# A change to a kernel

A Trainium2 kernel in raw Bass. Each change is traced through the code before it is run; then its result is given, and at the end why.

## The inputs

The reference program's inputs, by name, type and shape:

~~~text
L0_attn_a_hidden_states: float32 [2, 1024, 512]
L0_attn_a_Wq: float32 [512, 512]
L0_attn_a_Wc: float32 [512, 64]
L0_attn_a_Wk: float32 [64, 512]
L0_attn_a_Wv: float32 [64, 512]
L0_attn_a_Wo: float32 [512, 512]
L0_attn_b_w_attn: float32 [512, 1536]
L0_attn_b_b_attn: float32 [1536]
L0_attn_b_w_proj: float32 [512, 512]
L0_attn_b_b_proj: float32 [512]
L0_ffn_lora_A: float32 [8, 16, 512]
L0_ffn_lora_B: float32 [8, 512, 16]
L0_ffn_W: float32 [512, 512]
L0_ffn_bias: float32 [512]
L0_ffn_lora_weights: float32 [8]
~~~

## The kernel

This version passes the check below. Parts that the changes do not touch are left out, as marked.

~~~python
from contextlib import ExitStack
import itertools
import numpy as np
import concourse.bass as bass
from concourse import mybir
ALU = mybir.AluOpType
ACT = mybir.ActivationFunctionType
AX = mybir.AxisListType
BF16 = mybir.dt.bfloat16
F32 = mybir.dt.float32
F32R = mybir.dt.float32r
P = 128
B, S, D = 2, 1024, 512
# ... lines 14 to 18 left out
CHUNK = 512
NC = T // CHUNK
TPC = CHUNK // P
KC = D // P
# ... lines 23 to 29 left out
NEG = -1e30
# ... lines 31 to 37 left out
PAIR = 2
ROW_TILE = P // PAIR
# ... lines 40 to 113 left out
class Early:
    def __init__(self, nc, ctx, tag, causal, consts, ready, ps_m, rows, stores, pieces_early):
        self.pieces, self.stores = pieces_early, stores
        attention_plan(self, nc, ctx, tag, causal, consts, ready, ps_m, rows)
def attention_plan(early, nc, ctx, tag, causal, consts, ready, ps_m, rows_of_maxima):
# ... lines 119 to 122 left out
    for qh in range(2):
        last = (4 * (qh + 1)) if causal else 8
        for kt in range(last - (2 if causal else 0)):
            units.append((qh, [block(qh, kt)]))
        if causal:
            (_, _, _, at), (kt, off, n, _) = wide, narrow = block(qh, last - 2), block(qh, last - 1)
            units.append((qh, [wide, (kt, off, n, at - n)]))
    NU = len(units)
    pieces = []
    for qh in range(2):
        for pair in range(GH // PAIR):
            for qt in range(4 * qh, 4 * qh + 4):
                for half in range(2):
                    n = min(CHUNK, P * (qt + 1) - CHUNK * half) if causal else CHUNK
                    if n > 0:
                        pieces += [(pair, e, qt, half, n) for e in reversed(range(PAIR))]
    NPC = len(pieces)
    PPU = 4
    NPH = sum(qt < 4 for _, _, qt, _, _ in pieces)
    AHEAD = 48 if causal else 44
    columns = [sum(n for _, _, n, _ in blocks) for _, blocks in units]
    before_unit = [2 * round(NPC * sum(columns[:u]) / sum(columns) / 2) for u in range(NU + 1)]
    AT_ONCE = early.pieces == NPC
# ... lines 146 to 178 left out
    def sb(name, shape, dt):
        return ctx.enter_context(nc.sbuf_tensor(f"{tag}_{name}", shape, dt))
    def sem(name):
        return ctx.enter_context(nc.semaphore(f"{tag}_{name}"))
    slots = list(ready)
    mxp, negm, cparts, cturned = rows_of_maxima
    if causal:
        masks = sb("masks", [P, CHUNK + 2 * P + ROW_TILE], BF16)
        mask_of_query = masks[:, 0:CHUNK]
        mask_of_key = masks[:, CHUNK:CHUNK + 2 * P].rearrange("p (a n) -> p a n", a=2)
        half_ident = masks[:, CHUNK + 2 * P:]
# ... lines 190 to 200 left out
    def pool_maxima(pool):
        def split(columns):
            return columns.rearrange("p (e n) -> p e n", e=PAIR)
# ... lines 204 to 213 left out
    def sync_maxima(sp):
        def shift_rows(g, j, qh):
            sp.wait_ge(piece_taken, turned_item(g, qh) + 1)
            for tile in range(PAIR):
                row, n = ROW_TILE * tile + crow, TURNED // PAIR
                sp.dma_start(slots[j].q[row:row + SHIFT_ROWS, qh, :, :].rearrange("w n t -> w (n t)").rearrange(
# ... lines 220 to 224 left out
    def tensor_maxima(pe):
        def maxima(g, j, i):
            pair, e, qt, half, keys = pieces[i]
            if i == 0:
                if j >= READY:
                    pe.wait_ge(rows_set[j], SETS)
                    pe.wait_ge(first_loaded[j], K_LOAD)
                elif g:
                    slots[j].wait_loaded(pe)
                wait_past(pe, qk_loaded[j], loads(g) * LOAD - (K_LOAD if j >= READY else 0))
            wait_past(pe, piece_taken, item(g, i) + (1 - MXB))
            row = ROW_TILE * e
            q = slots[j].q[row:row + crow, qt // 4, pair, qt % 4 * P:(qt % 4 + 1) * P]
            k = slots[j].k[row:row + crow, pair, half * CHUNK:half * CHUNK + keys]
            pe.matmul(ps_m[:, bank_of(g, i), 0:keys], q, k, start=True, stop=True).then_inc(piece_ready, 1)
        def turn_maxima(g, qh):
            pe.wait_ge(parts_ready, g * 2 + (qh + 1))
            pe.wait_ge(piece_taken, turned_item(g, qh) + (1 - MXB))
            pe.matmul(ps_m[0:TURNED, turned_bank(g, qh), 0:P],
                      cparts[:, :, :, :].rearrange("p e w n -> p (e w n)").bitcast(F32),
                      consts["ident"][:, :], start=True, stop=True).then_inc(piece_ready, 1)
        def ahead(s, j, lo, hi):
            for x in range(lo, hi):
                past, i = divmod(x, NPC)
                g, slot = s + past, (j + past) % SLOTS
                if g < NG:
                    maxima(g, slot, i)
# ... lines 252 to 254 left out
    def vector_maxima(dve):
        def reduce_piece(g, i):
            pair, e, qt, half, keys = pieces[i]
# ... lines 258 to 284 left out
    def early_shares(parts):
        pairs = early.pieces // PAIR
        return [PAIR * (pairs * n // parts) for n in range(parts + 1)]
    def early_pool(pool):
        parts_of_maxima = pool_maxima(pool)
        for qh in range(2):
            if (NPH, NPC)[qh] <= early.pieces:
                parts_of_maxima(0, qh)
    def early_sync(sp):
        if causal:
            sp.dma_start(masks[:, :], consts["masks_d"]).then_inc(masks_loaded, 16)
    def early_shift(sp, qh):
        if AT_ONCE if qh else NPH + PPU <= early.pieces:
            sync_maxima(sp)(0, 0, qh)
    def early_tensor(pe):
        ahead, turn_maxima = tensor_maxima(pe)
        def pieces_from(lo, hi):
            if lo == 0:
                slots[0].wait_loaded(pe)
# ... lines 304 to 324 left out
    assert 0 < early.pieces <= min(AHEAD, NPC) and early.pieces % PAIR == 0
    early.shares, early.pool, early.sync, early.shift = early_shares, early_pool, early_sync, early_shift
    early.tensor, early.vector, early.banks = early_tensor, early_vector, ps_m
    def run(scale, q_d, k_d, v_d, o_d, z_d, alibi_d, ones_d, more, output, late, to_split, to_add):
        with ExitStack() as run_ctx:
            def sb(name, shape, dt):
                return run_ctx.enter_context(nc.sbuf_tensor(f"{tag}_{name}", shape, dt))
            def sem(name):
                return run_ctx.enter_context(nc.semaphore(f"{tag}_{name}"))
            slots.extend(more)
            for n in range(SLOTS - READY - len(more)):
                slots.append(Slot(sb(f"slot_qk{n}", [P, Slot.QK_WORDS], F32R),
# ... lines 337 to 339 left out
            ps_s = run_ctx.enter_context(nc.psum_tensor(f"{tag}_ps_s", [P, 4, CHUNK], F32))
# ... lines 341 to 354 left out
            def _(pool):
                early.stores.wait(pool, B)
                for g in range(READY, SLOTS):
                    slots[g].clear(pool, cleared[g])
                pool.wait_ge(cleared[READY], 1)
                slots[READY].load_k(pool, k_d, READY, alibi_d, first_loaded[READY])
                parts_of_maxima = pool_maxima(pool)
                if NPH > early.pieces:
                    parts_of_maxima(0, 0)
                if NPC > early.pieces:
                    parts_of_maxima(0, 1)
                for g in range(READY + 1, SLOTS):
# ... lines 367 to 369 left out
                    slots[g].load_k(pool, k_d, g, alibi_d, first_loaded[g])
# ... lines 371 to 392 left out
            def _(sp):
                shift_rows = sync_maxima(sp)
                def load(g, j):
                    slots[j].load_q(sp, q_d, g, qk_loaded[j])
                    slots[j].load_k(sp, k_d, g, alibi_d, qk_loaded[j])
                    slots[j].load_v(sp, v_d, g, v_loaded[j])
# ... lines 399 to 421 left out
                        load(s + (SLOTS - 1), (j + SLOTS - 1) % SLOTS)
                    store(s, 0)
                    if ahead:
                        shift_rows(s + 1, (j + 1) % SLOTS, 0)
                    store(s, 1)
                early.stores.wait(sp, B)
                def begin(g):
                    sp.wait_ge(cleared[g], 1)
                    slots[g].set_rows(sp, ones_d, rows_set[g])
                    slots[g].load_q(sp, q_d, g, qk_loaded[g])
                    slots[g].load_v(sp, v_d, g, v_loaded[g])
                if NPH + PPU > early.pieces:
                    shift_rows(0, 0, 0)
                begin(READY)
                for s in range(NG):
                    step(s, s % SLOTS, ahead=s + 1 < NG, loads=0 < s < NG - SLOTS + 1)
            @block.tensor
            def _(pe):
                ahead, _ = tensor_maxima(pe)
                def add_mask(to, mask, row):
                    tile = slice(row, row + ROW_TILE)
                    for half in range(2):
                        pe.matmul(to[:, half * ROW_TILE:(half + 1) * ROW_TILE], mask[tile, half, :],
                                  half_ident[tile, :], start=(half == 0), stop=False, skip_group_check=True)
                def scores(s, j, u, pair, e):
                    qh, blocks = units[u]
                    if u == first_of[qh] and pair == 0 and e == 0:
                        pe.wait_ge(shift_loaded, s * (2 * SHIFT) + SHIFT * (qh + 1))
                    if e == 0:
                        wait_past(pe, exp_done, s * NT + (2 * u + pair - 1))
                    row = ROW_TILE * e
                    to = ps_s[:, PAIR * pair + e, :]
                    for kt, off, n, at in blocks:
                        k = slots[j].k[row:row + rows, pair, kt * P:(kt + 1) * P]
                        q = slots[j].q[row:row + rows, qh, pair, off:off + n]
                        diagonal = causal and P * kt >= CHUNK * qh
                        if diagonal:
                            add_mask(to[:, at:at + P], mask_of_key, row)
                        mm = pe.matmul(to[:, at:at + n], k, q, start=not diagonal, stop=True, skip_group_check=diagonal)
                    if e == PAIR - 1:
                        mm.then_inc(score_ready, 1)
                def values(s, j, u, part):
                    qh, blocks = units[u]
                    (kt, off, n, at) = blocks[0]
                    if n == CHUNK:
                        ranges = [(kt, off + part * CHUNK // 2, CHUNK // 2, at + part * CHUNK // 2)]
                    else:
                        ranges = blocks if part else []
                    pe.wait_ge(exp_done, s * NT + (2 * u + 2))
                    if u == 0 and part == 0:
                        wait_past(pe, v_loaded[j], loads(s) * 16)
                    if u == first_of[qh] and part == 0:
                        wait_past(pe, out_copied, 2 * s + qh)
                    for kt, off, n, at in ranges:
                        last = part == 1 and u == last_of[qh] and (kt, off, n, at) == ranges[-1]
                        for h in range(GH):
                            mm = pe.matmul(ps_o[VW * h:VW * (h + 1), off:off + n],
                                           slots[j].v[:, kt, VW * h:VW * (h + 1)],
                                           p_sb[:, (2 * u + h // 2) % NP, h % 2, at:at + n],
                                           start=(u == first_of[qh] and part == 0), stop=last)
                    if part:
                        mm.then_inc(pv_done, 1)
                def values_behind(s, u, part):
                    if u:
                        values(s, s % SLOTS, u - 1, part)
                    elif s and not causal:
                        values(s - 1, (s - 1) % SLOTS, NU - 1, part)
                def half_unit(s, j, u, pair, lo, hi):
                    scores(s, j, u, pair, 0)
                    ahead(s, j, lo, min(lo + 1, hi))
                    scores(s, j, u, pair, 1)
                    ahead(s, j, min(lo + 1, hi), hi)
                def step(s, j):
                    for u in range(NU):
                        lo, hi = AHEAD + before_unit[u], AHEAD + before_unit[u + 1]
                        cut = lo + PAIR * ((hi - lo + PAIR) // (2 * PAIR))
                        half_unit(s, j, u, 0, lo, cut)
                        values_behind(s, u, 0)
                        half_unit(s, j, u, 1, cut, hi)
                        values_behind(s, u, 1)
# ... lines 502 to 513 stand in the diff
            def _(act):
                def copy_out(s, qh):
                    act.wait_ge(pv_done, s * NU + (last_of[qh] + 1))
                    wait_past(act, out_stored[qh], s * output.STORES)
                    act.activation(o_sb[:, qh, :], ps_o[:, :], ACT.Copy).then_inc(out_copied, 1)
                def step(s):
                    for u, (qh, blocks) in enumerate(units):
                        off = min(at for _, _, _, at in blocks)
                        wait_past(act, pv_done, s * NU + (u - 1))
                        for pair in range(2):
                            act.wait_ge(score_ready, s * NT + (2 * u + pair + 1))
                            act.activation(p_sb[:, (2 * u + pair) % NP, :, off:CHUNK],
                                           ps_s[:, 2 * pair:2 * pair + 2, off:CHUNK], ACT.Exp,
                                           scale=scale).then_inc(exp_done, 1)
                        if u == last_of[0] + 1:
                            copy_out(s, 0)
                        if u == 0 and s and not causal:
                            copy_out(s - 1, 1)
                    if causal or s == NG - 1:
                        copy_out(s, 1)
                early.stores.wait(act, B)
                for s in range(NG):
                    step(s)
            @block.vector
            def _(dve):
                ahead, _ = vector_maxima(dve)
                ahead(0, early.pieces, AHEAD)
                for s in range(NG):
                    ahead(s, AHEAD, AHEAD + NPC)
                    if s == NG - 3:
                        output.reciprocals(dve, 0)
                for c in range(2):
                    output.scale(dve, c)
                    if output.split:
                        output.low(dve, c)
    early.run = run
def bank_plan(tasks, last):
    place, uses = {}, [0] * BANKS
    for n, task in enumerate(tasks):
        in_turn = n if n < len(tasks) - last else n - (len(tasks) - last)
        bank = in_turn % (BANKS if n < len(tasks) - last else BANKS - EARLY_BANKS)
        place[task] = (bank, uses[bank], n)
        uses[bank] += 1
    return place, uses
EARLY_BANKS = 3
class Banks:
    def __init__(self, nc, ctx, tag, tasks, early=None, last=0):
        self.place, self.uses = bank_plan(tasks, last)
        self.done = 0
        assert len(self.place) == len(tasks)
        own = BANKS - (EARLY_BANKS if early else 0)
        ps = ctx.enter_context(nc.psum_tensor(f"{tag}_ps", [P, own, CHUNK], F32))
        self.ps = [ps[:, b, :] for b in range(own)]
        if early:
            self.ps += [early.banks[:, b, :] for b in range(EARLY_BANKS)]
        self.filled = ctx.enter_context(nc.semaphore(f"{tag}_filled"))
        self.drained = [ctx.enter_context(nc.semaphore(f"{tag}_drained{b}")) for b in range(BANKS)]
    def wait_left(self, pe):
        for b in range(BANKS - EARLY_BANKS, BANKS):
            pe.wait_ge(self.drained[b], self.uses[b])
    def out(self, task):
        return self.ps[self.place[task][0]]
    def wait_empty(self, pe, task):
        bank, before, _ = self.place[task]
        if before:
            pe.wait_ge(self.drained[bank], before)
    def wait_full(self, e, task):
        e.wait_ge(self.filled, self.place[task][2] + 1)
    def wait_drained(self, e, task):
        bank, before, _ = self.place[task]
        e.wait_ge(self.drained[bank], before + 1)
    def fill(self, task):
        assert self.place[task][2] == self.done, task
        self.done += 1
        return self.filled
    def drain(self, task):
        return self.drained[self.place[task][0]]
PARTS = 4
def store_parts(sp, q_d, k_d, c, i, parts, sem):
    b, half = c // 2, c % 2
# ... lines 594 to 613 left out
def split_products(pe, out, lhs, rhs, pieces, between=None, before_piece=None):
    steps = [(kc, a, b) for kc in range(pieces) for a, b in ((0, 0), (0, 1), (1, 0))]
# ... lines 616 to 622 left out
class Norm:
    def __init__(self, nc, ctx, tag, x_sb, consts, xn_memory=None):
        def sb(name, shape):
            return ctx.enter_context(nc.sbuf_tensor(f"{tag}_{name}", shape, F32))
        def sem(name):
            return ctx.enter_context(nc.semaphore(f"{tag}_{name}"))
        self.x_sb, self.minus_half = x_sb, consts["minus_half"]
# ... lines 630 to 639 left out
    def vector(self, dve, nth, c, turned=None):
        base = nth * 2 * TPC
        for t in range(TPC):
            dve.bn_stats(self.stats[:, t, :], self.x_sb[:, c * TPC + t, :]).then_inc(self.steps, 1)
# ... lines 644 to 651 left out
        for t in range(TPC):
            dve.tensor_scalar(self.xn[:, t, :], self.x_sb[:, c * TPC + t, :], self.mv[:, t, 0:1],
# ... lines 654 to 667 left out
def project_a(nc, env, first, early):
    x_sb, w, consts = env["x_sb"], env["w"], env["consts"]
# ... lines 670 to 672 left out
    for c in range(NC):
# ... lines 674 to 676 left out
        order += [("rotated", c, m) for m in range(KC)]
        order += turn_tasks[c + 1] if c + 1 < NC else []
        order += [("q", c, 1), ("q", c, 2), ("rotated", c, KC), ("rotated", c, KC + 1), ("q", c, 3),
                  ("rotated", c, KC + 2), ("rotated", c, KC + 3)]
# ... lines 681 to 688 left out
    with ExitStack() as ctx:
        def sb(name, shape, dt=F32):
            return ctx.enter_context(nc.sbuf_tensor(f"pa_{name}", shape, dt))
        def sem(name):
            return ctx.enter_context(nc.semaphore(f"pa_{name}"))
        banks = Banks(nc, ctx, "pa", order, early, len(order) - order.index(("latent", NC - 1)))
        norm = Norm(nc, ctx, "pa", x_sb, consts, env["ffn_xn"])
# ... lines 696 to 699 left out
        xnt = sb("xnt", [P, 2, KC, CHUNK], F32R)
        xnt_low = sb("xnt_low", [P, 2, KC, CHUNK], F32R)
        wq_high, wq_low = sb("wq_high", [P, KC, D], F32R), env["wq_low"]
# ... lines 703 to 729 left out
        def _(sp):
            for name in ("ident", "minus_half"):
                sp.dma_start(consts[name][:, :], env["ins"][name]).then_inc(consts_loaded, 16)
            for c in range(NC):
                sp.dma_start(x_sb[:, c * TPC:(c + 1) * TPC, :],
# ... lines 735 to 751 left out
            late = [
# ... lines 753 to 755 left out
                (env["ones"], env["ins"]["ones"]),
                (env["alibi"], env["ins"]["alibi"]),
# ... lines 758 to 778 left out
                            sp.wait_ge(late_loaded, 16 * (len(late) + 1))
                        for share in (2 * i, 2 * i + 1):
                            if share < PT:
                                first.load_share(sp, share, 0, env["qa_d"], env["ka_d"], env["va_d"], None, env["ones"])
                    if c == 0 and i == 0:
                        for dst, src in late:
                            sp.dma_start(dst, src).then_inc(late_loaded, 16)
                        sp.dma_start(w["bqk"][:, :], env["b_attn"][0:2 * D].rearrange("(m p) -> p m", p=P),
                                     allow_slow_non_contiguous=True).then_inc(late_loaded, 16)
            sp.wait_ge(late_loaded, 16 * (len(late) + 1))
        @block.tensor
        def _(pe):
            ident = consts["ident"]
            early_maxima, _ = early.tensor(pe)
            pe.wait_ge(consts_loaded, CONSTS)
            pe.wait_ge(lora_loaded, 16 * (KC + 2))
            for ot in range(KC):
                mm = pe.transpose(banks.out("loraB")[:, ot * P:(ot + 1) * P], lora_b[:, ot, :], ident[:, :])
            mm.then_inc(banks.fill("loraB"), 1)
            banks.wait_drained(pe, "loraB")
            pe.wait_ge(w_loaded, 16)
            for kc in range(KC):
                out = banks.out(("fold", kc))
                for ot in range(KC):
                    pe.matmul(out[:, ot * P:(ot + 1) * P], w_raw[:, ot, kc * P:(kc + 1) * P], ident[:, :],
                              start=(ot == 0), stop=False, skip_group_check=True)
                mm = pe.matmul(out, lora_a[:, kc * P:(kc + 1) * P], lora_bt[:, :], start=False, stop=True,
                               skip_group_check=True)
                mm.then_inc(banks.fill(("fold", kc)), 1)
            norm.transposes(pe, banks, 0, turn_tasks[0], ident)
            pe.wait_ge(attn_loaded, 64)
            pe.wait_ge(w_split, 2)
            pe.wait_ge(table_loaded, 48)
            for c in range(NC):
                def rotated(i):
                    task = ("rotated", c, i)
                    banks.wait_empty(pe, task)
                    banks.wait_drained(pe, plain_task(c, i))
                    pe.matmul(banks.out(task), rot[:, :], plain(i),
                              start=True, stop=True).then_inc(banks.fill(task), 1)
                x_parts = [lambda kc: xnt[:, c % 2, kc, :], lambda kc: xnt_low[:, c % 2, kc, :]]
                def query(m, between=None):
                    task = ("q", c, m)
                    banks.wait_empty(pe, task)
                    cols = slice(m * P, (m + 1) * P)
                    split_products(pe, banks.out(task), [lambda kc: wq_high[:, kc, cols], lambda kc: wq_low[:, kc, cols]],
                                   x_parts, KC, between).then_inc(banks.fill(task), 1)
                task = ("latent", c)
                banks.wait_empty(pe, task)
                split_products(pe, banks.out(task)[0:LATENT, :], [lambda kc: wc_high[:, kc, :], lambda kc: wc_low[:, kc, :]],
                               x_parts, KC, None, lambda kc: banks.wait_drained(pe, turn_tasks[c][kc])
                               ).then_inc(banks.fill(task), 1)
                query(0)
                banks.wait_drained(pe, ("latent", c))
                for m in range(KC):
                    task = ("k", c, m)
                    banks.wait_empty(pe, task)
                    pe.matmul(banks.out(task), w["k"][:, m * P:(m + 1) * P], latent[:, c % 2, :],
                              start=True, stop=True).then_inc(banks.fill(task), 1)
                for t in range(TPC):
                    task = ("v", c, t)
                    banks.wait_empty(pe, task)
                    pe.matmul(banks.out(task), latent[:, c % 2, t * P:(t + 1) * P], w["v"][:, :],
                              start=True, stop=True).then_inc(banks.fill(task), 1)
                for i in range(KC):
                    rotated(i)
                if c + 1 < NC:
                    norm.transposes(pe, banks, c + 1, turn_tasks[c + 1], ident)
                last = c == NC - 1
                def maxima(lo, hi):
                    if last:
                        early_maxima(PAIR * lo, PAIR * hi)
                if last:
                    banks.wait_left(pe)
                query(1, lambda half: maxima(0, half))
                query(2, lambda half: maxima(1 + half, 2 + half))
                maxima(3, 4)
                rotated(KC)
                rotated(KC + 1)
                query(3, lambda half: maxima(4 + half, 5 + half))
# ... lines 859 to 865 stand in the diff
                banks.wait_full(act, task)
                act.activation(dst, banks.out(task), ACT.Copy).then_inc(banks.drain(task), 1)
            def copy_plain(c, i):
                if c:
                    act.wait_ge(roped_ready, (c - 1) * PT + i + 1)
                copy(plain(i), plain_task(c, i))
            def high(c, i):
                n = c * PT + i
                if n >= PARTS:
                    act.wait_ge(parts_stored[n % PARTS], stored_counts(n // PARTS))
                act.wait_ge(roped_ready, n + 1)
                act.activation(parts[:, n % PARTS, 0, :], roped[:, n % MIX, :], ACT.Copy).then_inc(high_ready, 1)
            def turned(c, pieces):
                if c < NC:
                    for kc in pieces:
                        banks.wait_full(act, turn_tasks[c][kc])
                        act.activation(xnt[:, c % 2, kc, :], banks.out(turn_tasks[c][kc]),
                                       ACT.Copy).then_inc(x_high_ready, 1)
            act.wait_ge(attn_loaded, 64)
            act.activation(wq_high[:, :, :], w["q"][:, :, :], ACT.Copy).then_inc(w_high_ready, 1)
            act.activation(wc_high[:, :, :], w["c"][:, :, :], ACT.Copy).then_inc(w_high_ready, 1)
            def chunk_begun(c):
                banks.wait_full(act, ("latent", c))
                act.activation(latent[:, c % 2, :], banks.out(("latent", c))[0:LATENT, :],
                               ACT.Copy).then_inc(banks.drain(("latent", c)), 1)
                copy_plain(c, KC)
            for kc in range(KC):
                copy(w["eff"][:, kc, :], ("fold", kc))
            turned(0, range(KC))
            act.wait_ge(ones_set, 1)
            chunk_begun(0)
            for c in range(NC):
                for i in range(KC):
                    copy_plain(c, i)
                for t in range(TPC):
                    n = c * TPC + t
                    if n >= 2:
                        act.wait_ge(v_stored[n % 2], 16 * (n // 2))
                    task = ("v", c, t)
                    banks.wait_full(act, task)
                    act.activation(vt[:, n % 2, :, 0:DH], banks.out(task).rearrange("p (h d) -> p h d", d=DH),
                                   ACT.Copy).then_inc(banks.drain(task), 1)
                high(c, 0)
                for i in range(1, KC):
                    high(c, i)
                    if i == 1:
                        turned(c + 1, (0, 1))
                    if i == 2:
                        turned(c + 1, (2, 3))
                        copy_plain(c, KC + 1)
                copy_plain(c, KC + 2)
                copy_plain(c, KC + 3)
                high(c, KC)
                for i in range(KC + 1, PT):
                    high(c, i)
                    if i == KC + 1 and c + 1 < NC:
                        chunk_begun(c + 1)
        @block.gpsimd
        def _(pool):
            pool.memset(vt[:, :, :, :], 1.0).then_inc(ones_set, 1)
            first.clear(pool, first.cleared)
            def times_cos(c, i):
                n = c * PT + i
                if n >= MIX:
                    pool.wait_ge(roped_ready, n - MIX + 1)
                if n == 0:
                    pool.wait_ge(table_loaded, 48)
                banks.wait_drained(pool, plain_task(c, i))
                at = (c % 2) * CHUNK
                pool.tensor_tensor(by_cos[:, n % MIX, :], plain(i), cos[:, at:at + CHUNK],
                                   ALU.mult).then_inc(cos_ready, 1)
            pool.wait_ge(consts_loaded, CONSTS)
            norm.gpsimd(pool, 0)
            for n, (whole, high, low) in enumerate(((w["q"], wq_high, wq_low), (w["c"], wc_high, wc_low))):
                pool.wait_ge(w_high_ready, n + 1)
                pool.tensor_tensor(low[:, :, :], whole[:, :, :], high[:, :, :].bitcast(F32), ALU.subtract).then_inc(w_split, 1)
            norm.gpsimd(pool, 1)
            for c in range(NC):
                for i in range(PT):
                    if i == KC + 2 and c + 2 < NC:
# ... lines 946 to 949 left out
        def _(dve):
            early_maxima, _ = early.vector(dve)
            def rope(c, i):
                n = c * PT + i
                task = ("rotated", c, i)
# ... lines 955 to 973 left out
            def turned_low(c):
                for kc, task in enumerate(turn_tasks[c]):
                    dve.wait_ge(x_high_ready, c * KC + kc + 1)
                    dve.tensor_tensor(xnt_low[:, c % 2, kc, :], banks.out(task), xnt[:, c % 2, kc, :].bitcast(F32),
# ... lines 978 to 1002 left out
            early_maxima(8 * PAIR, early.pieces)
class Output:
    def __init__(self, nc, ctx, tag, o_d, z_d, rz_d, o_memory=None, sums=None, parts_memory=None):
        def sb(name, shape):
            return ctx.enter_context(nc.sbuf_tensor(f"{tag}_{name}", shape, F32))
        def sem(name):
            return ctx.enter_context(nc.semaphore(f"{tag}_{name}"))
# ... lines 1010 to 1074 left out
def output_and_ffn(nc, env, tag, output, w_out, nxt, w_eff, early, first=None, second=None):
    x_sb, w, consts = env["x_sb"], env["w"], env["consts"]
# ... lines 1077 to 1095 left out
    with ExitStack() as ctx:
        def sb(name, shape, dt=F32):
            return ctx.enter_context(nc.sbuf_tensor(f"{tag}_{name}", shape, dt))
        def sem(name):
            return ctx.enter_context(nc.semaphore(f"{tag}_{name}"))
        banks = Banks(nc, ctx, tag, order, early, KC + PT + TPC if nxt else 0)
        if nxt:
            cuts = early.shares(2 * (PT + TPC))
        f_norm = Norm(nc, ctx, tag + "_f", x_sb, consts, env["ffn_xn"] if nxt else None)
# ... lines 1105 to 1112 left out
        if nxt:
            q_norm = Norm(nc, ctx, tag + "_q", x_sb, consts)
# ... lines 1115 to 1131 left out
        def _(sp):
# ... lines 1133 to 1140 left out
            for k in range(STEPS):
# ... lines 1142 to 1145 left out
                if not nxt and 0 <= c < NC:
                    for t in range(TPC):
                        banks.wait_drained(sp, ("f", c, t))
                        row = (c * TPC + t) * P
                        sp.dma_start(env["out"][row:row + P, :], x_sb[:, c * TPC + t, :]).then_inc(out_stored, 16)
# ... lines 1151 to 1182 left out
        def _(pe):
            ident = consts["ident"]
            if nxt:
                early_maxima, finish = early.tensor(pe)
            def between(c, product):
                def maxima(half):
                    at = 2 * product + half
                    early_maxima(cuts[at], cuts[at + 1])
                return maxima if c == NC - 1 else None
# ... lines 1192 to 1244 left out
        def _(act):
            def turned(xnt, tasks):
                for kc, task in enumerate(tasks):
                    banks.wait_full(act, task)
                    act.activation(xnt[0][:, kc, :], banks.out(task),
                                   ACT.Copy).then_inc(turned_high if len(xnt) > 1 else banks.drain(task), 1)
# ... lines 1251 to 1273 left out
        def _(pool):
            for k in range(STEPS):
# ... lines 1276 to 1278 left out
                if k < NC:
                    f_norm.gpsimd(pool, k)
                    for t in range(TPC):
                        tile = x_sb[:, k * TPC + t, :]
# ... lines 1283 to 1295 left out
        def _(dve):
            def residual(kind, c, tiles=range(TPC)):
                for t in tiles:
                    task, tile = (kind, c, t), x_sb[:, c * TPC + t, :]
# ... lines 1300 to 1319 left out
            def turned_low(xnt, nth, tasks):
                for kc, task in enumerate(tasks):
                    dve.wait_ge(turned_high, nth * KC + kc + 1)
                    dve.tensor_tensor(xnt[1][:, kc, :], banks.out(task), xnt[0][:, kc, :].bitcast(F32),
                                      ALU.subtract).then_inc(banks.drain(task), 1)
            if nxt:
                early_maxima, finish = early.vector(dve)
            output.reciprocals(dve, 1)
            for k in range(STEPS):
                if nxt and k == 2:
                    dve.wait_ge(ones_set, 1)
                if k < NC:
                    residual("o", k, range(TPC - 1))
                if fast and 0 <= k - 1 < NC:
                    turned_low(f_xnt, k - 1, f_turns[k - 1])
                if k < NC:
                    residual("o", k, [TPC - 1])
                if nxt and 0 <= k - 2 < NC:
                    turned_low(q_xnt, k - 2, q_turns[k - 2])
                if k < NC:
                    f_norm.vector(dve, k, k, k and (lambda: banks.wait_full(dve, f_turns[k - 1][-1])))
                if 2 <= k + 1 < NC:
                    output.scale(dve, k + 1)
                    if fast:
                        output.low(dve, k + 1)
                c = k - 1
                if 0 <= c < NC:
                    residual("f", c)
                    if nxt:
                        q_norm.vector(dve, c, c, c and (lambda: banks.wait_full(dve, q_turns[c - 1][-1])))
                if nxt and k == 1:
                    for kc in range(KC):
                        dve.wait_ge(w_high_ready, kc + 1)
                        dve.tensor_tensor(w_qkv[1][:, kc, :], w_whole[kc], w_qkv[0][:, kc, :].bitcast(F32),
                                          ALU.subtract).then_inc(w_split, 1)
                c = k - 2
                if nxt and 0 <= c < NC:
                    def maxima(places):
                        for at in places:
                            if c == NC - 1 and at < 2 * (PT + TPC):
                                early_maxima(cuts[at], cuts[at + 1])
                    maxima((0, 1))
                    for i in range(PT + TPC):
                        maxima((2 * i + 2,))
                        if i < PT:
                            low(c, i)
                        else:
                            value(c, i - PT)
                        maxima((2 * i + 3,))
            if nxt:
                finish()
def build(nc, ins, out):
    env = {
        "x": ins["L0_attn_a_hidden_states"].rearrange("b s d -> (b s) d"),
        "out": out.rearrange("b s d -> (b s) d"),
        "Wq": ins["L0_attn_a_Wq"], "Wc": ins["L0_attn_a_Wc"], "Wk": ins["L0_attn_a_Wk"],
        "Wv": ins["L0_attn_a_Wv"], "Wo": ins["L0_attn_a_Wo"],
        "w_attn": ins["L0_attn_b_w_attn"], "b_attn": ins["L0_attn_b_b_attn"],
        "w_proj": ins["L0_attn_b_w_proj"], "b_proj": ins["L0_attn_b_b_proj"],
        "lora_A": ins["L0_ffn_lora_A"], "lora_B": ins["L0_ffn_lora_B"], "W": ins["L0_ffn_W"],
        "bias": ins["L0_ffn_bias"], "lora_weights": ins["L0_ffn_lora_weights"],
        "cos": ins["cos"], "sin": ins["sin"], "rot": ins["rot"], "ins": ins,
        "ones": nc.dram_tensor("ones_rows", [SHIFT_ROWS, GH // PAIR * S], F32).ap(),
        "alibi": nc.dram_tensor("alibi_rows", [NG * PAIR * ALIBI_ROWS, GH // PAIR * S], F32).ap(),
    }
    for a in "ab":
        env[f"q{a}_d"] = nc.dram_tensor(f"q{a}_parts", [2, 2 * B * D, CHUNK], F32).ap()
        env[f"k{a}_d"] = nc.dram_tensor(f"k{a}_parts", [2, B * D, S], F32).ap()
        env[f"v{a}_d"] = nc.dram_tensor(f"v{a}_tokens", [B * P, 8 * H * VW], F32).ap()
        env[f"o{a}_d"] = nc.dram_tensor(f"o{a}_sums", [B * D, S], F32).ap()
        env[f"z{a}_d"] = nc.dram_tensor(f"z{a}_sums", [2, B * H, CHUNK], F32).ap()
        env[f"rz{a}_d"] = nc.dram_tensor(f"z{a}_reciprocals", [2, B * H, CHUNK], F32).ap()
    with ExitStack() as ctx:
        def sb(name, shape, dt=F32):
            return ctx.enter_context(nc.sbuf_tensor(name, shape, dt))
        env["x_sb"] = sb("x_sb", [P, TILES, D])
        env["w"] = {
            "o": sb("w_o", [P, KC, D]), "eff": sb("w_eff", [P, KC, D]),
            "proj": sb("w_proj", [P, KC, D]), "bqk": sb("b_qk", [P, 2 * KC]), "bv": sb("b_v", [P, D]),
            "bias": sb("b_ffn", [P, D]), "bproj": sb("b_proj", [P, D]),
# ... lines 1400 to 1406 stand in the diff
        def at_here():
            return (nc.sbuf_base + 31) // 32 * 32
        ffn_at = at_here()
        ffn_memory = sb("ffn_memory", [P, Slot.QK_WORDS])
        second_qk = also("second_qk", ffn_at, Slot.QK_WORDS)
        env["ffn_xn"] = ffn_memory[:, 0:TPC * D].rearrange("p (t d) -> p t d", t=TPC)
        env["ffn_xnt"] = ffn_memory[:, TPC * D:].rearrange("p (k t) -> p k t", k=KC)
        env["wq_low"] = second_qk[:, TPC * D:].rearrange("p (k n) -> p k n", k=KC)
        slot_at = at_here()
        env["slot_memory"] = sb("slot_memory", [P, Slot.QK_WORDS + Slot.V_WORDS])
        slot_v = env["slot_memory"][:, Slot.QK_WORDS:]
        o_at = at_here()
        env["o_memory"] = sb("o_memory", [P, Slot.QK_WORDS])
        v_memory = sb("v_memory", [P, Slot.V_WORDS])
        slot_qk = also("slot_qk", slot_at, Slot.QK_WORDS)
        first = Slot(slot_qk, slot_v, False)
        second_v = sb("second_v", [P, Slot.V_WORDS])
        second_b = Slot(second_qk, second_v[:, :], True)
        env["a_sums"] = second_v[:, :].rearrange("p (a t) -> p a t", a=2)
        env["latent"] = second_v[0:LATENT, :].rearrange("p (a t) -> p a t", a=2)
        third_b = Slot(slot_qk, slot_v, True)
        env["first_qk"], env["second_qk"] = also("o_qk", o_at, Slot.QK_WORDS), second_qk
        first_b = Slot(env["first_qk"], v_memory[:, :], True)
        first.count_loads(nc, ctx, "first_a")
        first_b.count_loads(nc, ctx, "first_b")
        second_b.count_loads(nc, ctx, "second_b")
        ps_m = ctx.enter_context(nc.psum_tensor("ps_m", [P, EARLY_BANKS, CHUNK], F32))
        rows = (sb("mxp", [P, 2, 4 * GH, 2]), sb("negm", [P, 4 * GH]),
                sb("cparts", [P, PAIR, SHIFT_ROWS, 4 * GH // PAIR], F32R), sb("cturned", [SHIFT_ROWS * 4 * GH, P]))
        early_a = Early(nc, ctx, "a", False, consts, [first], ps_m, rows, Stores(nc, ctx, "a"), 24)
        early_b = Early(nc, ctx, "b", True, consts, [first_b, second_b], ps_m, rows, Stores(nc, ctx, "b"), 48)
        with ExitStack() as weights:
            w = env["w"]
            for name, shape in (("q", [P, KC, D]), ("c", [P, KC, LATENT]), ("k", [LATENT, D]), ("v", [LATENT, D])):
                w[name] = weights.enter_context(nc.sbuf_tensor(f"w_{name}", shape, F32))
            project_a(nc, env, first, early_a)
        with ExitStack() as both:
            output = Output(nc, both, "out_a", env["oa_d"], env["za_d"], env["rza_d"], env["o_memory"], env["a_sums"])
            early_a.run(DH ** -0.5, env["qa_d"], env["ka_d"], env["va_d"],
                        env["oa_d"], env["za_d"], None, env["ones"], [], output,
                        [(env["w"]["o"][:, :, :], env["Wo"].rearrange("(k p) n -> p k n", p=P))], [], [])
            output_and_ffn(nc, env, "mid", output, [env["w"]["o"]], True, [env["w"]["eff"]], early_b, first_b, second_b)
        with ExitStack() as both:
            output = Output(nc, both, "out_b", env["ob_d"], env["zb_d"], env["rzb_d"],
                            parts_memory=[second_qk, slot_qk])
            split = {name: [both.enter_context(nc.sbuf_tensor(f"w_{name}_{part}", [P, KC, D], F32R))
                            for part in ("high", "low")] for name in ("proj", "eff")}
            early_b.run(1.0 / DH, env["qb_d"], env["kb_d"], env["vb_d"],
                        env["ob_d"], env["zb_d"], env["alibi"], env["ones"], [third_b], output,
                        [(env["w"]["proj"][:, :, :], env["w_proj"].rearrange("(k p) n -> p k n", p=P))],
                        [(env["w"][name], *split[name]) for name in ("proj", "eff")],
                        [(env["x_sb"][:, n, :], env["w"]["bproj"][:, :]) for n in range(TILES)])
            output_and_ffn(nc, env, "fin", output, split["proj"], False, split["eff"], early_b)
def in_parts(x):
    bits = x.view(np.uint32)
    high = ((bits + np.uint32(0x7FF) + ((bits >> np.uint32(12)) & np.uint32(1))) & np.uint32(0xFFFFF000)).view(np.float32)
    return high, (x - high).astype(np.float32)
def shape_constants():
    inv_freq = (1.0 / np.float32(10000.0) ** (np.arange(0, DH, 2, dtype=np.float32) / np.float32(DH))).astype(np.float32)
    freqs = np.arange(S, dtype=np.float32)[:, None] * inv_freq
    angle = np.concatenate([freqs, freqs], axis=-1).T
    rot = np.zeros((P, P), np.float32)
    for i in range(P):
        if i % DH < DH // 2:
            rot[i + DH // 2, i] = -1.0
        else:
            rot[i - DH // 2, i] = 1.0
    row, column = (np.arange(P) % ROW_TILE)[:, None], np.arange(P)[None, :]
    masks = [np.zeros((P, CHUNK - P)), np.where(column > np.arange(P)[:, None], NEG, 0.0)]
    masks += [np.where(column > row + half * ROW_TILE, NEG, 0.0) for half in range(2)]
    masks = np.concatenate(masks + [np.where(row == np.arange(ROW_TILE)[None, :], 1.0, 0.0)], axis=1)
    base = 2 ** (-2 ** (-(np.log2(H) - 3)))
    slopes = (base ** np.arange(1, H + 1, dtype=np.float32)).astype(np.float32)
    ramp = (slopes[:, None] * np.float32(DH) * np.arange(S, dtype=np.float32)[None, :]).astype(np.float32)
    parts = np.stack(in_parts(ramp), axis=1)
    alibi = parts.reshape(GPB, GH // PAIR, PAIR, ALIBI_ROWS, S).transpose(0, 2, 3, 1, 4).reshape(-1, GH // PAIR * S)
    return {
        "cos": np.tile(np.cos(angle), (P // DH, 1)).astype(np.float32),
        "sin": np.tile(np.sin(angle), (P // DH, 1)).astype(np.float32),
        "rot": rot,
        "ident": np.eye(P, dtype=np.float32),
        "minus_half": np.full((P, 8), -0.5, np.float32),
        "masks": masks.astype(np.dtype("bfloat16")),
# ... lines 1490 to 1495 left out
def kernel(**inputs):
# ... lines 1497 to 1501 left out
    arrays, ins = {}, {}
    for name, a in host.items():
        arrays[f"in_{name}"] = a
        ins[name] = nc.dram_tensor(f"in_{name}", a.shape, mybir.dt.from_np(a.dtype), kind="ExternalInput").ap()
    out = nc.dram_tensor("out", (B, S, D), F32, kind="ExternalOutput").ap()
    build(nc, ins, out)
    r = run_bass_kernel_spmd(nc, [arrays], core_ids=[0])
    return r.results[0]["out"]
~~~

## The check

Each version is built for the chip and then run in the instruction-level simulator with its race detector on. The run must end, and the outputs must be finite and agree with the reference within bounds. A version can fail by a data race, a semaphore race, a deadlock, NaN or inf, wrong values, a read of memory that it has not written, or a refusal by the build. The simulator fills memory that was never written with NaN and refuses most reads of bytes that still belong to an earlier tile.

## Change 1, to the kernel above

~~~diff
--- before.py
+++ after.py
@@ -502,12 +502,13 @@
                     if causal or s == NG - 1:
                         values(s, j, NU - 1, 0)
                         values(s, j, NU - 1, 1)
-                def keep_clock(columns):
-                    x = consts["x"]
-                    pe.matmul(ps_s[:, 2 * PAIR - 1, 0:columns], x[:, 0:P], x[:, 0:columns], start=True, stop=True)
+                def keep_clock():
+                    pe.matmul(ps_s[:, 2 * PAIR - 1, :], slots[0].k[:, 0, 0:P], slots[0].k[:, 0, CHUNK:],
+                              start=True, stop=True)
                 for i in range(early.pieces, AHEAD, PAIR):
                     ahead(0, 0, i, min(i + PAIR, AHEAD))
-                    keep_clock(CHUNK // 2)
+                    keep_clock()
+                    keep_clock()
                 for s in range(NG):
                     step(s, s % SLOTS)
             @block.scalar
@@ -859,7 +860,17 @@
                 maxima(6, 7)
                 rotated(KC + 2)
                 rotated(KC + 3)
-                maxima(7, early.pieces // PAIR)
+                def keep_clock(times):
+                    spare = ("rotated", c, KC)
+                    if last:
+                        banks.wait_drained(pe, spare)
+                        for n in range(times):
+                            pe.matmul(banks.out(spare), wq_high[:, 0, 0:P], xnt[:, c % 2, 0, :], start=True, stop=True)
+                maxima(7, 8)
+                keep_clock(12)
+                for n in range(8, early.pieces // PAIR):
+                    maxima(n, n + 1)
+                    keep_clock(2)
         @block.scalar
         def _(act):
             def copy(dst, task):
@@ -1400,7 +1411,7 @@
         }
         consts = env["consts"] = {
             "ident": sb("ident", [P, P]), "minus_half": sb("minus_half", [P, 8]),
-            "masks_d": ins["masks"], "x": env["x_sb"][:, 0, :],
+            "masks_d": ins["masks"],
         }
         def also(name, memory_at, words):
             return nc.alloc_sbuf_tensor_at(name, [P, words], F32R, offset=memory_at)
~~~

### Trace

1. The hunks in order.
(a) In `run`, `keep_clock` loses its argument. It reads `slots[0].k[:, 0, 0:P]` and `slots[0].k[:, 0, CHUNK:]` instead of `consts["x"]`, writes all of `ps_s` bank 3, and runs twice per trip.
(b) In `project_a`, `maxima(7, early.pieces // PAIR)` is cut into `maxima(7, 8)` and single trips. A new `keep_clock(times)` waits for ("rotated", c, KC) to be drained, then writes that task's bank from `wq_high` and `xnt`.
(c) The `"x"` entry of `consts` goes.

2. Shapes for (a). `maxima` slices `k[row:row + crow, pair, half * CHUNK:half * CHUNK + keys]` with half up to 1, so k has S = 1024 columns. `CHUNK:` is therefore 512 columns. The stationary operand is 128 by 128, and the output `ps_s[:, 3, :]` is 512 fp32, exactly one 2 KiB bank. Slot memory is F32R, and `maxima` already uses this pair of views on PE. The operands are legal and stay in bounds.

3. How often does it run? `early_a` has pieces 24 and AHEAD 44, so i = 24, 26, ..., 42: ten trips, twenty matmuls. `early_b` has 48 pieces against AHEAD 48, so its loop is empty. Only slots[0] = `first` in the A phase is read this way.

4. Are all 128 partitions of k written? `maxima` reads `crow` rows at 0 and 64, and `scores` reads `rows`. The new read takes the full height, including any rows between `rows` and 64. The loads alone might leave those unwritten. `project_a` calls `first.clear(pool, first.cleared)`. For the later slots the code waits `pool.wait_ge(cleared[READY], 1)` before `load_k`, and `sp.wait_ge(cleared[g], 1)` before `set_rows` and `load_q`. The clear therefore touches memory that the k loads write, which fits a clear that reaches the padding rows. The body of `Slot.clear` is left out, so its exact reach stays unproved. If it missed those rows, the new matmul would be a read of memory that the kernel has not written.

5. What becomes of bank 3? The first real writer is `scores(0, 0, 0, 1, 1)`, with `start=not diagonal`. In A `causal` is False, so start is True with n = CHUNK = 512 for non-causal blocks. By the Trainium skill's PSUM page, such a matmul clears the bits and overwrites. ACT reads bank 3 only after `score_ready`, which that later matmul increments, and matmuls complete in program order. Neither scrap values nor a PE against ACT bank overlap survive this.

6. Is k stable and loaded during the loop? PE ran `slots[0].wait_loaded(pe)` at lo == 0 in the earlier block. `scores` for s = 0 reads the ones rows with no further load wait except `shift_loaded`, so the earlier wait has to cover them. SP's `shift_rows(0, 0, 0)` writes `slots[j].q`, not k. The next load of slot 0 is in `step` with 0 < s, after step 0's work, and every keep_clock precedes that work in PE order. Pool clears only slots from READY on. No writer meets the read.

7. Which bank is the spare in (b)? T = 2048 gives NC = 4 and a last c of 3. The printed tail of `order` is q1, q2, rot4, rot5, q3, rot6, rot7. This lies in the group after ("latent", 3), placed modulo BANKS - EARLY_BANKS = 5. rot4, rot5, q3, rot6 and rot7 are five consecutive tasks, so they take five different banks whatever comes before. No later task takes rot4's bank. Banks 5 to 7 belong to `ps_m` and are not touched.

8. Does a reader remain? `banks.wait_drained(pe, spare)` asks for before + 1 drains, so it includes rot4's own drain. `wait_empty` relies on the same increment. The rope lines with the increment are left out. PE then writes a bank with no reader left. Its own repeated writes are full-array matmuls in order, not different row tiles.

9. Deadlock at that wait? DVE's final `early_maxima(8 * PAIR, early.pieces)` is pieces 16 to 23, so everything DVE interleaves with the ropes is at most pieces 0 to 15. Before the first spare wait, PE has issued maxima(0..7) through `maxima(7, 8)`, which is pieces 0 to 15. Whatever DVE needs in front of rope(3, 4) is therefore already issued. Had the wait stood ahead of `maxima(7, 8)`, pieces 14 and 15 would be in question. Piece 15's own wait on `piece_taken` needs only earlier pieces. ACT and Pool wait for filled tasks, `roped_ready`, drains and stores, none of which comes from PE after this point. The wait can be met.

10. The tail: `range(8, 12)` gives n = 8, 9, 10, 11, pieces 16 to 23, the same set and order as before. Later `wait_drained` calls pass at once. For c < 3, `maxima` and `keep_clock` both do nothing.

11. Operands in (b): `wq_high` is F32R, written by ACT, and PE waited `w_split` 2, which follows `w_high_ready`. `xnt[:, 1, 0, :]` holds chunk 3. `turned(c + 1, ...)` does nothing at c = 3, so no rewrite follows. PE read both in `query(3)`. Shapes are 128x128 by 128x512 into one bank.

12. End of block: the last PE instruction now carries no increment, and `wq_high`, `xnt` and the bank are freed for the next block. If a block's end did not drain PE, Pool's `slots[g].clear` could meet the final read. The printed lines do not show the block's exit. DVE's closing pieces have no waiter inside `project_a` either, so the structure already depends on that exit. This remains a residual risk.

13. (c): the only printed user of `consts["x"]` was the old keep_clock. A user in left-out lines cannot be seen.

14. Weighing: no fault follows from the printed lines. The riskiest new access is the full-height k read, supported by `first.clear` before the loads, with its scrap result made harmless by the start=True scores. Next is the spare-bank write, closed by `banks.wait_drained(pe, spare)` and the five distinct banks. The forecast is a pass, with small weight on unwritten padding rows or the untracked final matmul.

Verdict before the run: it passes the check (chance of passing: 80 in 100).

### Result

The version passed the check. It also gave the right result on a Trainium2 chip.

## Why change 1 passed

A near version failed with a data race:

~~~text
RaceCondition: Single-core race (core 0)
WRITE(slot_qk_50) without proper synchronization with prior op READ(slot_qk_50) which is PE instruction #465, but this WRITE is only synchronized with PE instructions through #459. The current op is SDMA packets on HWDGE queue of SP (qSPDynamicHW) engines 0,1 (#105 on engine 0).
Prior Instruction I-2444 :  PE Matmult out=[dt.float32@a_ps_s_set+1536:[[2048, 128], [1, 512]]] in=[dt.float32r@slot_qk_50_set:[[4096, 128], [1, 512]], dt.float32r@slot_qk_50_set+2048:[[4096, 128], [1, 128]]] start_tensor_calc=True stop_tensor_calc=True tile_size=(128, 128) tile_position=(0, 0) 
[cut]
~~~

From that version to this one:

~~~diff
--- before.py
+++ after.py
@@ -504,5 +504,5 @@
                         values(s, j, NU - 1, 1)
                 def keep_clock():
-                    pe.matmul(ps_s[:, 2 * PAIR - 1, :], slots[0].k[:, 0, 0:P], slots[0].q[:, 0, 0, :],
+                    pe.matmul(ps_s[:, 2 * PAIR - 1, :], slots[0].k[:, 0, 0:P], slots[0].k[:, 0, CHUNK:],
                               start=True, stop=True)
                 for i in range(early.pieces, AHEAD, PAIR):
~~~

The easiest place to break was the second operand of the new `keep_clock` in `run`. It reads slot 0 at full height while SP is filling rows of the same slot. `shift_rows(0, 0, 0)` waits only for `piece_taken` and then writes `slots[j].q[row:row + SHIFT_ROWS, qh, ...]` with `row = ROW_TILE * tile + crow`. The maxima matmuls do not touch those rows, because they read `row:row + crow`. A full-height read of q does touch them, and the `piece_taken` count that SP waits for does not cover the later `keep_clock` matmuls.

The near version read `slots[0].q[:, 0, 0, :]`. Its message names a PE matmul into `a_ps_s_set+1536` (bank 3 of `ps_s`) with a moving operand at the start of `slot_qk_50`. The WRITE on `qSPDynamicHW` is ordered with PE only through #459, while the read is #465. The message does not quote the DMA's line; it is likely the `shift_rows` copy for `qh` 0.

This version takes both operands from k, `slots[0].k[:, 0, CHUNK:]`, which that DMA does not write. The scrap result is harmless, since `scores` restarts bank 3 with `start=not diagonal`. In `project_a`, `banks.wait_drained(pe, spare)` guards the other scrap bank. The rule that decides comes from the message: a write must be synchronized with the earlier read.

The trace in hindsight. The forecast was right. Step 6 decided it: `shift_rows` "writes `slots[j].q`, not k", which is the near version's difference.

Step 2 is false in "`maxima` already uses this pair of views on PE": `maxima` pairs a q slice with a k slice, each over `row:row + crow`, while the new `keep_clock` takes both operands from k at full height. The operands were legal all the same.

Step 12 is false in "DVE's closing pieces have no waiter inside `project_a` either". PE's `maxima` waits on `piece_taken` at `item(g, i) + (1 - MXB)`. With the three banks of `ps_m`, piece 23 waits for a count of at least 21, so pieces 16 to 20 do have a waiter; only the last ones lack one.

Steps 4 (reach of `Slot.clear`), 5 (block widths), 8 (the rope drain), 12 (block exit) and 13 rested on left-out lines. The pass settles for the checker the unwritten-row doubt, the untracked last matmul and any hidden user of `"x"`. The chip run gave the right result.

To carry over. When a filler matmul with no semaphore increment reads live buffers at full height, list every DMA still writing rows of that buffer and check that none hits the slice read. Rows that the real matmuls skip may be the ones still being written.
